# A change to a kernel

A Trainium2 kernel in Tile for eight cores. Each change is traced through the code before it is run; then its result is given, and at the end why.

## The reference

~~~python
import numpy as np
import jax
import jax.numpy as jnp
def _softmax(x, axis=-1):
    return jax.nn.softmax(x, axis=axis)
def _gelu(x):
    return jax.nn.gelu(x, approximate=True)
def _silu(x):
    return jax.nn.silu(x)
def _sigmoid(x):
    return jax.nn.sigmoid(x)
def _layernorm(x, axis=-1, eps=1e-05):
    m = jnp.mean(x, axis=axis, keepdims=True)
    v = jnp.var(x, axis=axis, keepdims=True)
    return (x - m) / jnp.sqrt(v + eps)
def _scatter_add(tgt, idx, src, axis=0):
    return tgt.at[idx].add(src)
def _segment_sum(src, seg, n):
    return jax.ops.segment_sum(src, seg, n)
kernel_name = 'mk_seq_postln_d1_jaxref_r8_c23313'
def setup_float32(seed: int=0):
    np.random.seed(seed)
    _w = jnp.asarray
    def _L0_attn_setup():
        import math
        import jax, jax.numpy as jnp
        import numpy as np
        B, C, D = (4, 256, 128)
        DQ = DV = 64
        H = 16
        key = jax.random.key(0)
        kx, kq, kk, kv, kw = jax.random.split(key, 5)
        x = jax.random.normal(kx, (B, C, D), dtype=jnp.float32)
        Q = jax.random.normal(kq, (DQ, D, H), dtype=jnp.float32) / math.sqrt(D)
        K = jax.random.normal(kk, (DQ, D, H), dtype=jnp.float32) / math.sqrt(D)
        V = jax.random.normal(kv, (DV, D, H), dtype=jnp.float32) / math.sqrt(D)
        W = jax.random.normal(kw, (D, DV, H), dtype=jnp.float32) / math.sqrt(DV)
        return {'x': x, 'Q': Q, 'K': K, 'V': V, 'W': W}
    _L0_attn_in = _L0_attn_setup()
    def _L0_ffn_setup():
        import jax, jax.numpy as jnp
        import numpy as np
        B, T, C, H, E, K = (4, 128, 128, 512, 8, 2)
        key = jax.random.key(0)
        ks = jax.random.split(key, 5)
        scale = 0.02
        return {'x': jax.random.normal(ks[0], (B, T, C), dtype=jnp.float32), 'Wg': jax.random.normal(ks[1], (C, E), dtype=jnp.float32) * scale, 'W1': jax.random.normal(ks[2], (E, C, H), dtype=jnp.float32) * scale, 'W3': jax.random.normal(ks[3], (E, C, H), dtype=jnp.float32) * scale, 'W2': jax.random.normal(ks[4], (E, H, C), dtype=jnp.float32) * scale}
    _L0_ffn_in = _L0_ffn_setup()
    _d = {'L0_attn_x': _L0_attn_in['x'], 'L0_attn_Q': _L0_attn_in['Q'], 'L0_attn_K': _L0_attn_in['K'], 'L0_attn_V': _L0_attn_in['V'], 'L0_attn_W': _L0_attn_in['W'], 'L0_ffn_Wg': _L0_ffn_in['Wg'], 'L0_ffn_W1': _L0_ffn_in['W1'], 'L0_ffn_W3': _L0_ffn_in['W3'], 'L0_ffn_W2': _L0_ffn_in['W2']}
    _x0 = _d['L0_attn_x']
    _d['L0_attn_x'] = jax.random.normal(jax.random.fold_in(jax.random.key(0), 1), (32, 256, 128), dtype=_x0.dtype)
    del _x0
    return _d
def reference_float32(L0_attn_x, L0_attn_Q, L0_attn_K, L0_attn_V, L0_attn_W, L0_ffn_Wg, L0_ffn_W1, L0_ffn_W3, L0_ffn_W2):
    def _L0_attn_ref(x, Q, K, V, W):
        import math
        import jax, jax.numpy as jnp
        import numpy as np
        B, C, D = (4, 256, 128)
        DQ = DV = 64
        H = 16
        d_query, d_embed, num_heads = Q.shape
        d_value = V.shape[0]
        sq = math.sqrt(d_query / d_embed)
        sv = math.sqrt(d_value / d_embed)
        q = jnp.einsum('qdh,bcd->bhcq', Q, x) * sq
        k = jnp.einsum('qdh,bcd->bhcq', K, x) * sq
        v = jnp.einsum('vdh,bcd->bhcv', V, x) * sv
        att = jnp.einsum('bhcq,bhCq->bhcC', q, k) / d_query
        T = x.shape[1]
        causal = jnp.arange(T)[:, None] >= jnp.arange(T)[None, :]
        att = jnp.where(causal, att, -jnp.inf)
        p = jax.nn.softmax(att, axis=-1)
        y = jnp.einsum('bhcC,bhCv->bhcv', p, v)
        z = jnp.einsum('dvh,bhcv->bcd', W, y) * (math.sqrt(d_embed / d_value) / num_heads)
        return z
    def _L0_ffn_ref(x, Wg, W1, W3, W2):
        import jax, jax.numpy as jnp
        import numpy as np
        B, T, C, H, E, K = (4, 128, 128, 512, 8, 2)
        Bb, Tt, Cc = x.shape
        x_flat = x.reshape(-1, Cc)
        logits = x_flat @ Wg
        probs = jax.nn.softmax(logits, axis=-1)
        top_w, top_idx = jax.lax.top_k(probs, K)
        top_w = top_w / jnp.sum(top_w, axis=-1, keepdims=True)
        combine = jnp.sum(jax.nn.one_hot(top_idx, E, dtype=x.dtype) * top_w[..., None], axis=1)
        h1 = jnp.einsum('nc,ech->neh', x_flat, W1)
        h3 = jnp.einsum('nc,ech->neh', x_flat, W3)
        hidden = jax.nn.silu(h1) * h3
        expert_out = jnp.einsum('neh,ehc->nec', hidden, W2)
        out = jnp.einsum('ne,nec->nc', combine, expert_out)
        return out.reshape(Bb, Tt, Cc)
    x = L0_attn_x
    x = _layernorm(x + _L0_attn_ref(x, L0_attn_Q, L0_attn_K, L0_attn_V, L0_attn_W), axis=-1)
    x = _layernorm(x + _L0_ffn_ref(x, L0_ffn_Wg, L0_ffn_W1, L0_ffn_W3, L0_ffn_W2), axis=-1)
    return x
_drawn_inputs = setup_float32
def setup_float32(seed=0):
    import zlib
    import numpy as np
    out = dict(_drawn_inputs(seed))
    spreads = {}
    factors = {'L0_attn_Q': 8.0,
     'L0_attn_K': 8.0,
     'L0_ffn_Wg': 7.786,
     'L0_ffn_W1': 6.866,
     'L0_ffn_W3': 6.826,
     'L0_ffn_W2': 6.834}
    for name, (base, spread) in spreads.items():
        noise = np.random.default_rng([zlib.crc32(name.encode()), seed]).standard_normal(out[name].shape)
        drawn = base * np.exp(spread * noise) if base else spread * noise
        out[name] = jnp.asarray(drawn.astype(out[name].dtype))
    for name, factor in factors.items():
        out[name] = (out[name] * factor).astype(out[name].dtype)
    return out
def setup_inputs():
    return {k: jnp.asarray(v).astype(jnp.bfloat16) for k, v in setup_float32(0).items()}
def reference(**inputs):
    out = reference_float32(**{k: v.astype(jnp.float32) for k, v in inputs.items()})
    return jax.tree.map(lambda v: v.astype(jnp.bfloat16), out)
~~~

## The kernel

This version passes the check below.

~~~python
from contextlib import ExitStack
import concourse.bass as bass
import concourse.tile as tile
from concourse import mybir
from concourse.kernels.custom_comms.operand import get_peer_info
from concourse.libnrt import PhysicalAddress, logical_to_physical_core_id
BF = mybir.dt.bfloat16
F16 = mybir.dt.float16
F32 = mybir.dt.float32
ACT = mybir.ActivationFunctionType
ALU = mybir.AluOpType
AX = mybir.AxisListType
H = 16
C = 104
def input_shard_spec():
    return {"L0_attn_x": (("core_a", "core_b", "hbm"), None, None)}
def kernel(tc, ins, outs):
    nc = tc.nc
    x_d, Q_d, K_d, V_d, W_d = (ins["L0_attn_" + k] for k in ("x", "Q", "K", "V", "W"))
    Wg_d, W1_d, W3_d, W2_d = (ins["L0_ffn_" + k] for k in ("Wg", "W1", "W3", "W2"))
    out_d = outs[0]
    with (
        tc.sbuf_pool(name="c", bufs=1) as cp,
        tc.sbuf_pool(name="w", bufs=3) as wp,
        tc.tile_pool(name="d", bufs=1, space=bass.MemoryType.DRAM) as dp,
        tc.psum_pool(name="ps", bufs=8) as ps,
        ExitStack() as stack,
    ):
        xtm = cp.tile([128, 8, 128], BF, name="xtm")
        xv = x_d[:, :, :].flatten_outer_dims().rearrange("(n p) d -> p n d", p=128)
        nc.sync.dma_start(out=xtm[:, 0:4], in_=xv[:, 0:4])
        qk = cp.tile([128, 2048], BF, name="qk")
        nc.sync.dma_start(out=qk[0:64, :], in_=Q_d[:, :, :].rearrange("q d h -> q (d h)"))
        nc.scalar.dma_start(out=qk[64:128, :], in_=K_d[:, :, :].rearrange("q d h -> q (d h)"))
        vn = cp.tile([64, 2048], BF, name="vn")
        nc.scalar.dma_start(out=vn[:], in_=V_d[:, :, :].rearrange("q d h -> q (d h)"))
        nc.sync.dma_start(out=xtm[:, 4:8], in_=xv[:, 4:8])
        wn = cp.tile([128, 1024], BF, name="wn")
        nc.sync.dma_start(out=wn[:], in_=W_d[:, :, :].rearrange("d v h -> d (v h)"))
        wg = cp.tile([128, 8], BF, name="wg")
        nc.sync.dma_start(out=wg[:], in_=Wg_d[:, :])
        w1 = cp.tile([128, 8, 512], BF, name="w1")
        w3 = cp.tile([128, 8, 512], BF, name="w3")
        w2 = cp.tile([128, 8, 4, 128], BF, name="w2")
        nc.sync.dma_start(out=w1[:], in_=W1_d[:, :, :].rearrange("e c h -> c e h"))
        nc.sync.dma_start(out=w3[:], in_=W3_d[:, :, :].rearrange("e c h -> c e h"))
        nc.sync.dma_start(out=w2[:], in_=W2_d[:, :, :].rearrange("e (j p) c -> p e j c", p=128))
        idf = cp.tile([128, 128], F32, name="idf")
        nc.gpsimd.memset(idf[:], 0.0)
        ident = nc.gpsimd.affine_select(out=idf[:], in_=idf[:], pattern=[[-1, 128]], compare_op=ALU.not_equal,
                                        fill=1.0, base=0, channel_multiplier=1)
        idb = cp.tile([128, 128], BF, name="idb")
        idh = cp.tile([128, 128], F16, name="idh")
        nc.vector.tensor_copy(idb[:], idf[:])
        nc.vector.tensor_copy(idh[:], idf[:])
        id16 = cp.tile([128, 128], BF, name="id16")
        nc.vector.tensor_scalar(id16[:], idf[:], 16.0, None, op0=ALU.mult)
        nhalf = cp.tile([128, 4], F32, name="nhalf")
        nc.vector.memset(nhalf[:], -0.5)
        every = [cp.tile([128, n, 7, 256], BF, name="every%d" % i) for i, n in enumerate((2, 1, 1))]
        for t in (every[0][:, 0], every[0][:, 1], every[1][:, 0], every[2][:, 0]):
            m = nc.gpsimd.memset(t.bitcast(F32), 0.0)
            tc.add_manual_dep(m.ins, ident.ins.name,
                              mybir.DependencyInfo(mybir.DependencyClass.NoSync, mybir.DependencyReason.DATA),
                              reason="the identity comes first")
        xT = cp.tile([128, 1024], BF, name="xT")
        qkw = cp.tile([128, 2, H, 64], BF, name="qkw")
        vw = cp.tile([128, H, 64], BF, name="vw")
        ww = cp.tile([128, 8, 128], BF, name="ww")
        wnp = cp.tile([128, H, 64], BF, name="wnp")
        def W_warm(n):
            pt = ps.tile([128, 128], F32, tag="s", name="pt")
            for _ in range(n):
                nc.tensor.matmul(pt[:], lhsT=idb[:], rhs=idb[:], start=True, stop=True)
        def W_x(hf):
            pt = ps.tile([128, 4, 128], BF, tag="s", name="pt")
            for t in range(4):
                nc.tensor.transpose(pt[:, t, :], xtm[:, 4 * hf + t, :], idb[:])
            nc.vector.tensor_copy(xT[:, 512 * hf:512 * hf + 512], pt[:].rearrange("p a b -> p (a b)"))
        def W_qk(h, n):
            qkv = qk[:].rearrange("p (d h) -> p h d", h=H)
            pt = ps.tile([128, n, 2, 64], BF, tag="s", name="pt")
            for i in range(n):
                nc.tensor.transpose(pt[:, i].rearrange("p a b -> p (a b)"), qkv[:, h + i, :], idb[:])
            nc.vector.tensor_copy(qkw[:, 0, h:h + n, :], pt[:, :, 0, :])
            nc.scalar.copy(qkw[:, 1, h:h + n, :], pt[:, :, 1, :])
        def W_v():
            vnv = vn[:].rearrange("p (d h) -> p h d", h=H)
            pt = ps.tile([128, 16, 64], BF, tag="s", name="pt")
            for i in range(16):
                nc.tensor.transpose(pt[:, i, :], vnv[:, i, :], idb[0:64, 0:64])
            nc.vector.tensor_copy(vw[:, 0:8, :], pt[:, 0:8, :])
            nc.any.tensor_copy(vw[:, 8:16, :], pt[:, 8:16, :])
        def W_wp(i):
            nc.gpsimd.tensor_copy(wnp[:, 4 * i:4 * i + 4, :], wn[:].rearrange("p (v h) -> p h v", h=H)[:, 4 * i:4 * i + 4, :])
        sel = cp.tile([128, 2, 2, 128], F16, name="sel")
        def W_sel(t):
            nc.gpsimd.memset(sel[:, t], 0.0)
            for n in range(2):
                nc.gpsimd.affine_select(out=sel[:, t, n], in_=sel[:, t, n], pattern=[[2, 128]],
                                        compare_op=ALU.not_equal, fill=1.0, base=n - 128 * t, channel_multiplier=-1)
        def W_w():
            pt = ps.tile([128, 8, 128], BF, tag="s", name="pt")
            for i in range(8):
                nc.tensor.transpose(pt[:, i, :], wnp[:, 2 * i:2 * i + 2, :].rearrange("p a b -> p (a b)"), idb[:])
            nc.any.tensor_copy(ww[:], pt[:])
        outv = out_d[:, :, :].rearrange("(r b) (p n) d -> p b r (n d)", p=128, b=4)
        outsb = cp.tile([128, 8, 128], BF, name="outsb")
        rl = cp.tile([128, 8, H], F32, name="rl")
        rk_all = cp.tile([128, 4, 2, 8], F16, name="rk_all")
        rs_all = cp.tile([128, 8], F32, name="rs_all")
        bad = cp.tile([128, 1], mybir.dt.int32, name="bad")
        flag = cp.tile([128, 32], BF, name="flag")
        def iota(shape, pattern, base, mult, dt, name):
            t = cp.tile([128] + shape, dt, name=name)
            nc.gpsimd.iota(t[:], pattern, base=base, channel_multiplier=mult, allow_small_or_imprecise_dtypes=True)
            return t
        i8 = iota([8], [[1, 8]], 0, 0, F32, "i8")
        ic = iota([C, 8], [[1, C], [0, 8]], 1, 0, F16, "ic")
        cmask = cp.tile([128, 128], F32, name="cmask")
        nc.gpsimd.memset(cmask[:], 0.0)
        nc.gpsimd.affine_select(out=cmask[:], in_=cmask[:], pattern=[[-1, 128]], compare_op=ALU.is_ge, fill=-3e38,
                                base=0, channel_multiplier=1)
        tri = cp.tile([128, 128], BF, name="tri")
        nc.gpsimd.memset(tri[:], 1.0)
        nc.gpsimd.affine_select(out=tri[:], in_=tri[:], pattern=[[1, 128]], compare_op=ALU.is_gt, fill=0.0, base=0,
                                channel_multiplier=-1)
        ones = cp.tile([128, 128], BF, name="ones")
        nc.vector.memset(ones[:], 1.0)
        slot = cp.tile([C, 1], F32, name="slot")
        nc.gpsimd.iota(slot[:], [[0, 1]], base=1, channel_multiplier=1, allow_small_or_imprecise_dtypes=True)
        rows = dp.tile([1, 4, 2, 2, 16, 64], F16, name="rows")
        again = dp.tile([128, 4, 7, 256], BF, name="again")
        flags = cp.tile([128, 8, 32], BF, name="flags")
        nc.gpsimd.memset(flags[:], 0.0)
        cc = stack.enter_context(tc.collective(replica_groups=[list(range(8))], shared_outs=[t[:] for t in every] + [flags[:], again[:]],
                                               sems=6))
        def gather(bs, sems, every):
            for arm in tc.SwitchCoreId([mybir.EngineType.Pool], n=256):
                rank = arm.logical % 8
                base = arm.logical - rank
                pas = [PhysicalAddress.from_phys(logical_to_physical_core_id(base + r, arm.node_id_4), node_id=arm.node_id_4)
                       for r in range(8)]
                assert pas[rank].phys == arm.pa.phys
                if rank == 0:
                    tot = sum(bin(get_peer_info(pas[r], pas[0]).peer_dma_mask).count("1") for r in range(1, 8))
                    cc.wait_entry_barrier(synchronizes=[every[:]])
                    cc.wait_inc(cc.sems[sems], tot * len(bs), acquire=[every[:]])
                else:
                    pi = get_peer_info(arm.pa, pas[0])
                    if every is again:
                        for b in bs:
                            nc.gpsimd.dma_start(
                                out=again[:, b], in_=outsb[:, 2 * b:2 * b + 2, :].rearrange("p a b -> p (a b)")
                                .unsqueeze(1).to_broadcast([128, 7, 256]))
                    for b in bs:
                        cc.remote_dma(every[:, b - bs[0], rank - 1, :], outsb[:, 2 * b:2 * b + 2, :].rearrange("p a b -> p (a b)"),
                                      remote_sem=cc.sems[sems], pid=pi.peer_pid,
                                      routing_id=pi.peer_routing_id, dma_engine_mask=pi.peer_dma_mask)
            for b in bs:
                nc.scalar.dma_start(out=outv[:, b, 0], in_=outsb[:, 2 * b:2 * b + 2, :].rearrange("p a b -> p (a b)"))
                nc.sync.dma_start(out=outv[:, b, 1:8], in_=every[:, b - bs[0]])
        groups = [[]]
        def phase(inst):
            groups[-1].append(inst)
            if len(groups) > 1:
                for p in groups[-2]:
                    tc.add_manual_dep(inst.ins, p.ins.name,
                                      mybir.DependencyInfo(mybir.DependencyClass.NoSync, mybir.DependencyReason.DATA),
                                      reason="keep the activation table")
        tiny = cp.tile([128, 1], F32, name="tiny")
        nc.vector.memset(tiny[:], 0.0)
        def new_phase(func):
            groups.append([])
            phase(nc.scalar.activation(tiny[:], tiny[:], func))
        epst = cp.tile([128, 1], F32, name="epst")
        nc.vector.memset(epst[:], 1e-5)
        def layernorm_last(r, dst):
            st = wp.tile([128, 2, 6], F32, tag="st", name="st")
            mv = wp.tile([128, 2, 2], F32, tag="mv", name="mv")
            rs = wp.tile([128, 2], F32, tag="rs", name="rs")
            for i in range(2):
                nc.vector.bn_stats(st[:, i, :], r[:, i, :])
                nc.vector.bn_aggr(mv[:, i, :], st[:, i, :])
            nc.scalar.activation(rs[:], mv[:, :, 1], ACT.Abs_reciprocal_sqrt, bias=epst[:])
            for i in range(2):
                nc.vector.tensor_scalar(dst[:, i, :], r[:, i, :], mv[:, i, 0:1], rs[:, i:i + 1],
                                        op0=ALU.subtract, op1=ALU.mult)
        def layernorm(r, dst, n, eps, rs=None):
            st = wp.tile([128, n, 6], F32, tag="st", name="st")
            mv = wp.tile([128, n, 2], F32, tag="mv", name="mv")
            for i in range(n):
                nc.vector.bn_stats(st[:, i, :], r[:, i, :])
            for i in range(n):
                nc.vector.bn_aggr(mv[:, i, :], st[:, i, :])
            if rs is None:
                rs = wp.tile([128, n], F32, tag="rs", name="rs")
            nc.vector.tensor_scalar(rs[:, 0:n], mv[:, :, 1], eps, None, op0=ALU.add)
            nc.gpsimd.tensor_tensor(rs[:, 0:n], rs[:, 0:n], nhalf[:, 0:n], op=ALU.pow)
            for i in range(n):
                nc.vector.tensor_scalar(dst[:, i, :], r[:, i, :], mv[:, i, 0:1], rs[:, i:i + 1],
                                        op0=ALU.subtract, op1=ALU.mult)
        qkTs, vs = {}, {}
        def start_half(hf):
            qkTs[hf] = wp.tile([128, 2, 8, 512], F16, tag="qkT", name="qkT", bufs=2)
            vs[hf] = wp.tile([128, 4, H, 65], F16, tag="v", name="v", bufs=2)
            nc.gpsimd.memset(vs[hf][:, :, :, 64:65], 1.0)
        def P_qk(hf, p, w):
            pj = ps.tile([128, 512], F32, tag="s", name="pj")
            nc.tensor.matmul(pj[:], lhsT=qkw[:, w, 2 * p:2 * p + 2, :].rearrange("p a b -> p (a b)"),
                             rhs=xT[:, 512 * hf:512 * hf + 512], start=True, stop=True)
            nc.any.tensor_copy(qkTs[hf][:, w, p, :], pj[:])
        def P_v(hf, t, g):
            pj = ps.tile([128, 8, 64], F32, tag="s", name="pj")
            nc.tensor.matmul(pj[:].rearrange("p a b -> p (a b)"),
                             lhsT=xT[:, 512 * hf + 128 * t:512 * hf + 128 * t + 128],
                             rhs=vw[:, 8 * g:8 * g + 8, :].rearrange("p a b -> p (a b)"),
                             start=True, stop=True)
            nc.any.tensor_copy(vs[hf][:, t, 8 * g:8 * g + 8, 0:64], pj[:])
        D = {}
        def S(b, p):
            d = D.setdefault(b, {})
            if p == 0:
                d["y"] = wp.tile([128, 2, H, 64], F16, tag="y", name="y", bufs=2)
            qkT = qkTs[b // 2]
            o = 256 * (b % 2)
            s = [ps.tile([128, 512], F32, tag="s", name="s") for _ in range(2)]
            for j in range(2):
                q = qkT[64 * j:64 * j + 64, 0, p, :]
                k = qkT[64 * j:64 * j + 64, 1, p, :]
                nc.tensor.matmul(s[j][:, 0:256], lhsT=k[:, o:o + 128], rhs=q[:, o:o + 256], start=True, stop=True)
                nc.tensor.matmul(s[j][:, 256:384], lhsT=k[:, o + 128:o + 256], rhs=q[:, o + 128:o + 256],
                                 start=True, stop=True)
            e = wp.tile([128, 2, 3, 128], BF, tag="e", name="e", bufs=6)
            for j in range(2):
                phase(nc.scalar.activation(e[:, j].rearrange("p b c -> p (b c)"), s[j][:, 0:384], ACT.Exp,
                                           scale=0.5 / 64))
            nc.gpsimd.affine_select(out=e[:, :, 0:3:2, :], in_=e[:, :, 0:3:2, :],
                                    pattern=[[0, 2], [0, 2], [1, 128]], compare_op=ALU.is_ge,
                                    fill=0.0, base=0, channel_multiplier=-1)
            d["e", p] = e
        def V(b, p):
            d = D[b]
            e, v, vt = d["e", p], vs[b // 2], 2 * (b % 2)
            yp = ps.tile([128, 2, 2, 65], F32, tag="s", name="yp")
            for j in range(2):
                hh = 2 * p + j
                nc.tensor.matmul(yp[:, 0, j, :], lhsT=e[:, j, 0, :], rhs=v[:, vt, hh, :], start=True, stop=True)
                nc.tensor.matmul(yp[:, 1, j, :], lhsT=e[:, j, 1, :], rhs=v[:, vt, hh, :], start=True, stop=False)
                nc.tensor.matmul(yp[:, 1, j, :], lhsT=e[:, j, 2, :], rhs=v[:, vt + 1, hh, :],
                                 start=False, stop=True)
            rr = rl[:, 2 * b:2 * b + 2, 2 * p:2 * p + 2]
            nc.vector.reciprocal(rr, yp[:, :, :, 64])
            nc.vector.tensor_tensor(d["y"][:, :, 2 * p:2 * p + 2, :], yp[:, :, :, 0:64],
                                    rr.unsqueeze(3).to_broadcast([128, 2, 2, 64]), op=ALU.mult)
        def T(b, qt):
            pt = ps.tile([128, 8, 128], F16, tag="s", name="pty")
            for p in range(8):
                nc.tensor.transpose(pt[:, p, :],
                                    D[b]["y"][:, qt, 2 * p:2 * p + 2, :].rearrange("p a b -> p (a b)"), idh[:])
            D[b]["yT", qt] = wp.tile([128, 8, 128], F16, tag="yT", name="yT", bufs=2)
            if b == 3:
                nc.scalar.copy(D[b]["yT", qt][:], pt[:])
            else:
                nc.vector.tensor_copy(D[b]["yT", qt][:], pt[:])
        def Z(b, qt):
            if qt == 0:
                D[b]["r1"] = ps.tile([128, 2, 128], F32, tag="s", name="r1")
            r1 = D[b]["r1"]
            nc.tensor.matmul(r1[:, qt, :], lhsT=id16[:], rhs=xtm[:, 2 * b + qt, :], start=True, stop=False)
            for p in range(8):
                nc.tensor.matmul(r1[:, qt, :], lhsT=D[b]["yT", qt][:, p, :], rhs=ww[:, p, :], start=False,
                                 stop=(p == 7))
            if qt == 1:
                D[b]["x1"] = wp.tile([128, 2, 128], F16, tag="x1", name="x1", bufs=4)
                with tc.high_priority():
                    layernorm(r1, D[b]["x1"], 2, 256e-5, rs_all[:, 2 * b:2 * b + 2])
        def R1(b):
            with tc.high_priority():
                R1_(b)
        def R1_(b):
            d = D[b]
            d["x1T"] = wp.tile([128, 2, 128], F16, tag="x1T", name="x1T", bufs=2)
            pt = ps.tile([128, 2, 128], F16, tag="s", name="ptx")
            for t in range(2):
                nc.tensor.transpose(pt[:, t, :], d["x1"][:, t, :], idh[:])
            nc.vector.tensor_copy(d["x1T"][:], pt[:])
        def R2(b):
            with tc.high_priority():
                R2_(b)
        def R2_(b):
            d = D[b]
            lg = ps.tile([128, 2, 8], F32, tag="s", name="lg")
            for t in range(2):
                nc.tensor.matmul(lg[:, t, :], lhsT=d["x1T"][:, t, :], rhs=wg[:], start=True, stop=True)
            m8 = wp.tile([128, 2, 8], F32, tag="m8", name="m8")
            ix = wp.tile([128, 2, 8], mybir.dt.uint32, tag="ix", name="ix")
            for t in range(2):
                nc.vector.max_with_indices(m8[:, t, :], ix[:, t, :], lg[:, t, :])
            oh = wp.tile([128, 2, 2, 8], F32, tag="oh", name="oh")
            nc.vector.tensor_tensor(oh[:], i8[:].unsqueeze(1).unsqueeze(1).to_broadcast([128, 2, 2, 8]),
                                    ix[:, :, 0:2].unsqueeze(3).to_broadcast([128, 2, 2, 8]), op=ALU.is_equal)
            mk = wp.tile([128, 2, 8], BF, tag="mk", name="mk")
            nc.vector.tensor_tensor(mk[:], oh[:, :, 0, :], oh[:, :, 1, :], op=ALU.add)
            d["mk"], d["m8"], d["oh"] = mk, m8, oh
        def R3(b):
            with tc.high_priority():
                R3_(b)
        def R3_(b):
            d = D[b]
            mk = d["mk"]
            cu = ps.tile([128, 2, 8], F32, tag="s", name="cu")
            nc.tensor.matmul(cu[:, 0, :], lhsT=tri[:], rhs=mk[:, 0, :], start=True, stop=True)
            nc.tensor.matmul(cu[:, 1, :], lhsT=tri[:], rhs=mk[:, 1, :], start=True, stop=False)
            nc.tensor.matmul(cu[:, 1, :], lhsT=ones[:], rhs=mk[:, 0, :], start=False, stop=True)
            rk = rk_all[:, b]
            nc.vector.scalar_tensor_tensor(rk, cu[:], 1.0, mk[:], op0=ALU.add, op1=ALU.mult)
            pm = wp.tile([128, 2, C, 8], F16, tag="pm", name="pm", bufs=2)
            for t in range(2):
                nc.vector.tensor_tensor(pm[:, t], ic[:], rk[:, t:t + 1, :].to_broadcast([128, C, 8]),
                                        op=ALU.is_equal)
            d["pm"] = pm
        def R4(b):
            with tc.high_priority():
                R4_(b)
        def R4_(b):
            d = D[b]
            m8, oh, pm = d["m8"], d["oh"], d["pm"]
            df = wp.tile([128, 2, 1], F32, tag="df", name="df")
            nc.vector.tensor_tensor(df[:], m8[:, :, 0:1], m8[:, :, 1:2], op=ALU.subtract)
            nc.scalar.activation(df[:], df[:], ACT.Tanh, scale=0.5)
            gg = wp.tile([128, 2, 2], F32, tag="gg", name="gg")
            nc.vector.tensor_scalar(gg[:, :, 0:1], df[:], 0.5, 0.5, op0=ALU.mult, op1=ALU.add)
            nc.vector.tensor_scalar(gg[:, :, 1:2], df[:], -0.5, 0.5, op0=ALU.mult, op1=ALU.add)
            og = wp.tile([128, 2, 2, 8], F32, tag="og", name="og")
            nc.vector.tensor_tensor(og[:].rearrange("p a b c -> p (a b) c"),
                                    oh[:].rearrange("p a b c -> p (a b) c"),
                                    gg[:].rearrange("p a b -> p (a b)").unsqueeze(2).to_broadcast([128, 4, 8]),
                                    op=ALU.mult)
            rc = wp.tile([128, 2, 8, 2], F16, tag="rc", name="rc", bufs=2)
            nc.vector.tensor_copy(rc[:, 0].rearrange("p e t -> p t e"), rk_all[:, b])
            nc.vector.tensor_tensor(rc[:, 1].rearrange("p e t -> p t e"), og[:, :, 0, :], og[:, :, 1, :], op=ALU.add)
            d["rc"] = rc
        def N(b):
            d = D[b]
            pt = ps.tile([32, 128], F16, tag="s", name="ptr")
            nc.tensor.transpose(pt[:], d["rc"][:].rearrange("p a b c -> p (a b c)"), idh[:])
            rt = wp.tile([32, 2, 64], F16, tag="rt", name="rt", bufs=2)
            nc.vector.tensor_copy(rt[:], pt[:].rearrange("r (q n) -> r n q", n=2))
            for a in range(2):
                nc.sync.dma_start(out=rows[0, b, a].rearrange("n r q -> r n q"), in_=rt[16 * a:16 * a + 16])
            d["rb"] = wp.tile([C, 2, 2, 8, 128], F16, tag="rb", name="rb", bufs=2)
            nc.sync.dma_start(out=d["rb"][:].rearrange("p a n e t -> p (a n e t)"),
                              in_=rows[:, b].rearrange("o a n r q -> o (a n r q)").to_broadcast([C, 4096]))
        def O(b, n):
            m = D[b]["rb"][:, 0, n]
            nc.vector.tensor_scalar(m, m, slot[:], None, op0=ALU.is_equal)
        def Q(b, k):
            n, e = k // 4, 2 * (k % 4)
            rb = D[b]["rb"]
            nc.gpsimd.tensor_tensor(rb[:, 0, n, e:e + 2], rb[:, 0, n, e:e + 2], rb[:, 1, n, e:e + 2], op=ALU.mult)
        def X(b):
            d = D[b]
            d["xgT"] = wp.tile([128, 8, C], F16, tag="xgT", name="xgT", bufs=3)
            d["eos"] = wp.tile([C, 8, 128], BF, tag="eos", name="eos", bufs=3)
            for g in range(2):
                xp = ps.tile([128, 4 * C], F32, tag="s", name="xp")
                for t in range(2):
                    nc.tensor.matmul(xp[:], lhsT=d["x1"][:, t, :],
                                     rhs=d["pm"][:, t, C // 2 * g:C // 2 * g + C // 2, :].rearrange("p a b -> p (a b)"),
                                     start=(t == 0), stop=(t == 1))
                nc.any.tensor_copy(d["xgT"][:, :, C // 2 * g:C // 2 * g + C // 2],
                                   xp[:].rearrange("p (c e) -> p e c", e=8))
        def Hs(b, e):
            d = D[b]
            hp = [ps.tile([128, 4 * C], F32, tag="s", name="hp") for _ in range(2)]
            for i, w in enumerate((w1, w3)):
                for j in range(4):
                    nc.tensor.matmul(hp[i][:, C * j:C * j + C], lhsT=w[:, e, 128 * j:128 * j + 128],
                                     rhs=d["xgT"][:, e, :], start=True, stop=True)
            sl = wp.tile([128, 4 * C], BF, tag="sl", name="sl")
            phase(nc.scalar.activation(sl[:], hp[0][:], ACT.Silu))
            hid = wp.tile([128, 4 * C], BF, tag="hid", name="hid", bufs=4)
            nc.vector.tensor_tensor(hid[:], sl[:], hp[1][:], op=ALU.mult)
            d["hid", e] = hid
        def E(b, e):
            d = D[b]
            if e % 4 == 0 or (b == 3 and e == 7):
                d["eo"] = ps.tile([C, 4, 128], F32, tag="s", name="eo")
            for j in range(4):
                nc.tensor.matmul(d["eo"][:, e % 4, :], lhsT=d["hid", e][:, C * j:C * j + C], rhs=w2[:, e, j, :],
                                 start=(j == 0), stop=(j == 3))
            if b == 3 and e == 6:
                with tc.high_priority():
                    nc.vector.tensor_copy(d["eos"][:, 4:7, :], d["eo"][:, 0:3, :])
            elif b == 3 and e == 7:
                with tc.high_priority():
                    nc.vector.tensor_copy(d["eos"][:, 7, :], d["eo"][:, 3, :])
            elif e % 4 == 3:
                nc.any.tensor_copy(d["eos"][:, e - 3:e + 1, :], d["eo"][:])
        def Cm(b, part):
            d = D[b]
            if part == 0:
                d["cm"] = ps.tile([128, 2, 128], F32, tag="s", name="cm")
            cm = d["cm"]
            for t in range(2):
                for k in range(2 if part == 0 else 0):
                    nc.tensor.matmul(cm[:, t, :], lhsT=sel[:, k, t, :], rhs=d["x1"][:, k, :],
                                     start=(t == 0 and k == 0), stop=False, skip_group_check=True)
                for e in ((0, 1, 2, 3), (4, 5, 6, 7), (4, 5, 6), (7,))[part]:
                    nc.tensor.matmul(cm[:, t, :], lhsT=d["rb"][:, 0, t, e, :], rhs=d["eos"][:, e, :],
                                     start=False, stop=(t == 1 and e == 7), skip_group_check=True)
            if part == 1:
                with tc.high_priority():
                    layernorm(cm, outsb[:, 2 * b:2 * b + 2, :], 2, 1e-5)
            if part == 3:
                layernorm_last(cm, outsb[:, 2 * b:2 * b + 2, :])
        def pipeline(first, items, second, extra, lag, double=range(0)):
            n, k = len(items), 0
            while k < n + lag:
                steps = range(k, min(k + (2 if k in double else 1), n + lag))
                for i in steps:
                    if i < n:
                        first(*items[i])
                for i in steps:
                    for f in extra.get(i, []):
                        f()
                for i in steps:
                    if i >= lag:
                        second(*items[i - lag])
                k = steps[-1] + 1
        def L(f, *a):
            return lambda: f(*a)
        def join(*ds):
            out = {}
            for d in ds:
                for k, v in d.items():
                    out.setdefault(k, []).extend(v)
            return out
        def spread(fs, n):
            return {i: fs[len(fs) * i // n:len(fs) * (i + 1) // n] for i in range(n)}
        def pairs(bs):
            return [(b, p) for b in bs for p in range(8)]
        def check():
            n = 8 * H
            fl = cp.tile([128, n + 8 + 64], BF, name="fl")
            lo = cp.tile([128, n], F32, name="lo")
            rlv = rl[:].rearrange("p a b -> p (a b)")
            nc.vector.tensor_scalar(lo[:], rlv, 1e-30, None, op0=ALU.is_ge)
            nc.vector.scalar_tensor_tensor(fl[:, 0:n], rlv, 1e30, lo[:], op0=ALU.is_le, op1=ALU.mult)
            nc.vector.tensor_scalar(fl[:, n:n + 8], rs_all[:], 1e-15, None, op0=ALU.is_ge)
            nc.vector.tensor_scalar(fl[:, n + 8:], rk_all[:].rearrange("p a b c -> p (a b c)"), float(C), None,
                                    op0=ALU.is_le)
            tot = cp.tile([128, 1], BF, name="tot")
            with nc.allow_low_precision("counts to 200, exact in bf16"):
                nc.vector.tensor_reduce(tot[:], fl[:], axis=AX.X, op=ALU.add)
            pa = ps.tile([128, 512], F32, tag="s", name="pa")
            pb = ps.tile([128, 512], F32, tag="s", name="pb")
            for t in (pa, pb):
                nc.tensor.matmul(t[:, 511:512], lhsT=ones[:], rhs=tot[:], start=True, stop=True)
            D["psum"] = pa, pb
            nc.vector.tensor_scalar(flag[:], pa[:, 511:512].to_broadcast([128, 32]), 128 * (n + 72) - 0.5, None,
                                    op0=ALU.is_lt)
        def share():
            cc.remote_dma_broadcast_einops(flags[:], flag[:], remote_sem=cc.sems[4], repeat="R p f -> S p R f")
            cc.wait_inc(cc.sems[4], 16, acquire=[flags[:]])
            nc.vector.tensor_reduce(bad[:], flags[:, :, 0], axis=AX.X, op=ALU.max)
        def safe(b, pa, pb):
            def tile_(shape, dt, name):
                return wp.tile(shape, dt, tag="safe_" + name, name="safe_" + name, bufs=1)
            tok = slice(256 * b, 256 * b + 256)
            vy = wp.tile([128, 2, 2, 1024], F32, tag="qkT", name="vy", bufs=2)
            v = vy[:, 0]
            y = vy[:, 1].rearrange("p a (h d) -> p a h d", h=H)
            for t in range(2):
                for g in range(2):
                    pj = pa[:, 0:512]
                    nc.tensor.matmul(pj, lhsT=xT[:, 256 * b + 128 * t:256 * b + 128 * t + 128],
                                     rhs=vw[:, 8 * g:8 * g + 8, :].rearrange("p a b -> p (a b)"),
                                     start=True, stop=True)
                    nc.vector.tensor_copy(v[:, t, 512 * g:512 * g + 512], pj)
            for h in range(H):
                qk_ = tile_([64, 2, 256], F32, "qk")
                for w in range(2):
                    pj = pa[0:64, 0:256]
                    nc.tensor.matmul(pj, lhsT=qkw[:, w, h, :], rhs=xT[:, tok], start=True, stop=True)
                    nc.vector.tensor_copy(qk_[:, w, :], pj)
                for t in range(2):
                    n = 128 * (t + 1)
                    sp = pb[:, 0:256]
                    nc.tensor.matmul(sp[:, 0:n], lhsT=qk_[:, 0, 128 * t:128 * t + 128], rhs=qk_[:, 1, 0:n],
                                     start=True, stop=True)
                    sc = tile_([128, 256], F32, "sc")
                    if t:
                        nc.vector.tensor_scalar(sc[:, 0:128], sp[:, 0:128], 0.5 / 64, None, op0=ALU.mult)
                    nc.vector.scalar_tensor_tensor(sc[:, n - 128:n], sp[:, n - 128:n], 0.5 / 64, cmask[:],
                                                   op0=ALU.mult, op1=ALU.add)
                    mx = tile_([128, 1], F32, "mx")
                    nc.vector.tensor_reduce(mx[:], sc[:, 0:n], axis=AX.X, op=ALU.max)
                    nc.vector.tensor_scalar(sc[:, 0:n], sc[:, 0:n], mx[:], None, op0=ALU.subtract)
                    pe = tile_([128, 256], F32, "pe")
                    nc.scalar.activation(pe[:, 0:n], sc[:, 0:n], ACT.Exp)
                    l = tile_([128, 1], F32, "l")
                    nc.vector.tensor_reduce(l[:], pe[:, 0:n], axis=AX.X, op=ALU.add)
                    nc.vector.reciprocal(l[:], l[:])
                    pT = tile_([128, 2, 128], F32, "pT")
                    yp = pb[:, 256:320]
                    for k in range(t + 1):
                        pt = pa[:, 256:384]
                        nc.tensor.transpose(pt, pe[:, 128 * k:128 * k + 128], idf[:])
                        nc.vector.tensor_copy(pT[:, k, :], pt)
                    for k in range(t + 1):
                        nc.tensor.matmul(yp, lhsT=pT[:, k, :], rhs=v[:, k, 64 * h:64 * h + 64],
                                         start=(k == 0), stop=(k == t))
                    nc.vector.tensor_scalar(y[:, t, h, :], yp, l[:], None, op0=ALU.mult)
            ww32 = tile_([128, 8, 128], F32, "ww")
            nc.vector.tensor_copy(ww32[:], ww[:])
            wg32 = tile_([128, 8], F32, "wg")
            nc.vector.tensor_copy(wg32[:], wg[:])
            x1 = tile_([128, 2, 128], F32, "x1")
            x1T = tile_([128, 2, 128], F32, "x1T")
            x1Tb = tile_([128, 256], BF, "x1Tb")
            r = tile_([128, 2, 128], F32, "r")
            cbs = tile_([128, 2, 8], F32, "cb")
            for t in range(2):
                yT = tile_([128, 8, 128], F32, "yT")
                for p in range(8):
                    pt = pa[:, 256:384]
                    nc.tensor.transpose(pt, y[:, t, 2 * p:2 * p + 2, :].rearrange("p a b -> p (a b)"), idf[:])
                    nc.vector.tensor_copy(yT[:, p, :], pt)
                z = pa[:, 384:512]
                for p in range(8):
                    nc.tensor.matmul(z, lhsT=yT[:, p, :], rhs=ww32[:, p, :], start=(p == 0), stop=(p == 7))
                nc.vector.scalar_tensor_tensor(r[:, t, :], z, 1.0 / 16, xtm[:, 2 * b + t, :],
                                               op0=ALU.mult, op1=ALU.add)
            layernorm(r, x1, 2, 1e-5)
            for t in range(2):
                pt = pa[:, 256:384]
                nc.tensor.transpose(pt, x1[:, t, :], idf[:])
                nc.vector.tensor_copy(x1T[:, t, :], pt)
                nc.vector.tensor_copy(x1Tb[:, 128 * t:128 * t + 128], pt)
                lg = pb[:, 320:328]
                nc.tensor.matmul(lg, lhsT=x1T[:, t, :], rhs=wg32[:], start=True, stop=True)
                m8 = tile_([128, 8], F32, "m8")
                ix = tile_([128, 8], mybir.dt.uint32, "ix")
                nc.vector.max_with_indices(m8[:], ix[:], lg)
                oh = tile_([128, 2, 8], F32, "oh")
                nc.vector.tensor_tensor(oh[:], i8[:].unsqueeze(1).to_broadcast([128, 2, 8]),
                                        ix[:, 0:2].unsqueeze(2).to_broadcast([128, 2, 8]), op=ALU.is_equal)
                df = tile_([128, 1], F32, "df")
                nc.vector.tensor_tensor(df[:], m8[:, 0:1], m8[:, 1:2], op=ALU.subtract)
                nc.scalar.activation(df[:], df[:], ACT.Tanh, scale=0.5)
                gg = tile_([128, 2], F32, "gg")
                nc.vector.tensor_scalar(gg[:, 0:1], df[:], 0.5, 0.5, op0=ALU.mult, op1=ALU.add)
                nc.vector.tensor_scalar(gg[:, 1:2], df[:], -0.5, 0.5, op0=ALU.mult, op1=ALU.add)
                nc.vector.tensor_scalar(oh[:, 0, :], oh[:, 0, :], gg[:, 0:1], None, op0=ALU.mult)
                nc.vector.scalar_tensor_tensor(cbs[:, t, :], oh[:, 1, :], gg[:, 1:2], oh[:, 0, :],
                                               op0=ALU.mult, op1=ALU.add)
            r2 = tile_([128, 2, 128], F32, "r2")
            nc.vector.tensor_copy(r2[:], x1[:])
            for e in range(8):
                hid = tile_([128, 4, 256], BF, "hid")
                for j in range(4):
                    hp = [pa[:, 0:256], pa[:, 256:512]]
                    for i, w in enumerate((w1, w3)):
                        nc.tensor.matmul(hp[i], lhsT=w[:, e, 128 * j:128 * j + 128], rhs=x1Tb[:],
                                         start=True, stop=True)
                    sl = tile_([128, 256], BF, "sl")
                    nc.scalar.activation(sl[:], hp[0], ACT.Silu)
                    nc.vector.tensor_tensor(hid[:, j, :], sl[:], hp[1], op=ALU.mult)
                for t in range(2):
                    eo = pb[:, 384:512]
                    for j in range(4):
                        nc.tensor.matmul(eo, lhsT=hid[:, j, 128 * t:128 * t + 128], rhs=w2[:, e, j, :],
                                         start=(j == 0), stop=(j == 3))
                    nc.vector.scalar_tensor_tensor(r2[:, t, :], eo, cbs[:, t, e:e + 1], r2[:, t, :],
                                                   op0=ALU.mult, op1=ALU.add)
            sel32 = tile_([128, 2, 2, 128], F32, "sel")
            nc.vector.tensor_copy(sel32[:], sel[:])
            for n in range(2):
                z = pa[:, 256 + 128 * n:384 + 128 * n]
                for t in range(2):
                    nc.tensor.matmul(z, lhsT=sel32[:, t, n, :], rhs=r2[:, t, :], start=(t == 0), stop=(t == 1))
                nc.vector.tensor_copy(r[:, n, :], z)
            layernorm(r, outsb[:, 2 * b:2 * b + 2, :], 2, 1e-5)
        def guard():
            rv = nc.values_load(bad[0:1, 0:1], min_val=0, max_val=1)
            with tc.If(rv > 0, preferred_fallthrough_block=False):
                for b in range(4):
                    safe(b, *D["psum"])
                gather([0, 1, 2, 3], 5, again)
        def gates(b, step, n):
            return {step + i: [L(Q, b, n * i + k) for k in range(n)] for i in range(8 // n)}
        with tc.manual_schedule(engines={mybir.EngineType.PE, mybir.EngineType.Pool}):
            new_phase(ACT.Exp)
            start_half(0)
            start_half(1)
            W_warm(20)
            W_x(0)
            W_qk(0, 4)
            P_qk(0, 0, 0)
            P_qk(0, 0, 1)
            W_qk(4, 8)
            P_qk(0, 1, 0)
            P_qk(0, 1, 1)
            qk2 = {p: [L(P_qk, 0, p, 0), L(P_qk, 0, p, 1)] for p in range(8)}
            p1 = [L(P_qk, 1, p, w) for p in range(8) for w in range(2)]
            v1 = [L(P_v, 1, t, g) for g in range(2) for t in range(4)]
            p1 = p1[0:4] + v1[0:2] + p1[4:8] + v1[2:4] + p1[8:12] + v1[4:6] + p1[12:16] + v1[6:8]
            pipeline(S, pairs(range(4)), V, join({
                0: qk2[2], 1: [L(W_v)] + qk2[3], 2: [L(P_v, 0, 0, 0), L(P_v, 0, 1, 0), L(W_qk, 12, 4)] + qk2[4],
                3: qk2[5] + [L(P_v, 0, 0, 1)], 4: qk2[6] + [L(P_v, 0, 1, 1)], 5: qk2[7] + [L(W_x, 1)],
                6: [L(P_v, 0, 2, 0), L(P_v, 0, 3, 0)], 10: [L(W_w)], 9: [L(W_sel, 0)], 11: [L(W_sel, 1)], 7: [L(P_v, 0, 2, 1), L(P_v, 0, 3, 1)],
                12: [L(T, 0, 0), L(T, 0, 1)], 13: [L(Z, 0, 0)], 14: [L(Z, 0, 1)], 18: [L(R1, 0)], 19: [L(R2, 0)],
                21: [L(R3, 0), L(R4, 0)], 23: [L(N, 0), L(X, 0)], 33: [L(O, 0, 0), L(O, 0, 1)]}, {
                20: [L(T, 1, 0), L(T, 1, 1)], 21: [L(Z, 1, 0)], 22: [L(Z, 1, 1)], 26: [L(R1, 1)], 27: [L(R2, 1)],
                29: [L(R3, 1), L(R4, 1)], 31: [L(N, 1), L(X, 1)]}, {
                28: [L(T, 2, 0)], 29: [L(T, 2, 1)], 30: [L(Z, 2, 0)], 31: [L(Z, 2, 1)]},
                {4 + i: [L(W_wp, i)] for i in range(4)}, {7 + i: p1[3 * i // 2:3 * (i + 1) // 2] for i in range(16)}), lag=3, double=range(0, 0))
            new_phase(ACT.Silu)
            pipeline(Hs, pairs(range(4)), E, join(gates(0, 0, 2), gates(1, 6, 2), gates(2, 14, 2), gates(3, 22, 2), {
                1: [L(R1, 2)], 2: [L(T, 3, 0), L(R2, 2)], 3: [L(T, 3, 1), L(Z, 3, 0)],
                6: [L(R3, 2), L(R4, 2)], 4: [], 5: [L(Z, 3, 1), L(O, 1, 0), L(O, 1, 1)], 8: [L(N, 2)], 11: [L(X, 2)],
                8: [L(N, 2), L(Cm, 0, 0)], 9: [L(R1, 3)], 10: [L(R2, 3)],
                13: [L(R3, 3), L(R4, 3), L(O, 2, 0), L(O, 2, 1)], 12: [L(Cm, 0, 1)], 15: [L(N, 3)], 17: [L(X, 3)]}, {
                16: [L(Cm, 1, 0)], 20: [L(Cm, 1, 1)],
                21: [lambda: gather([0, 1], 0, every[0]), L(O, 3, 0), L(O, 3, 1)],
                22: [L(check)], 24: [L(Cm, 2, 0)], 27: [L(Cm, 2, 1)],
                28: [L(share), lambda: gather([2], 1, every[1])], 33: [L(Cm, 3, 0)]}), lag=3)
            Cm(3, 2)
            new_phase(ACT.Abs_reciprocal_sqrt)
            Cm(3, 3)
        gather([3], 2, every[2])
        guard()
~~~

## The check

Each version is built for the chip and then run in the instruction-level simulator with its race detector on. The run must end, and the outputs must be finite and agree with the reference within bounds. A version can fail by a data race, a semaphore race, a deadlock, NaN or inf, wrong values, a read of memory that it has not written, or a refusal by the build. The simulator fills memory that was never written with NaN and refuses most reads of bytes that still belong to an earlier tile. Tile gives a tile its slot at its first write; tiles of one tag take their slots in the order in which the code first writes them, while other ready work may be reordered; a deadlock over slots is found when the kernel is built.

## Change 1, to the kernel above

~~~diff
--- before.py
+++ after.py
@@ -349,8 +349,14 @@
             nc.vector.tensor_copy(rt[:], pt[:].rearrange("r (q n) -> r n q", n=2))
             for a in range(2):
                 nc.sync.dma_start(out=rows[0, b, a].rearrange("n r q -> r n q"), in_=rt[16 * a:16 * a + 16])
-            d["rb"] = wp.tile([C, 2, 2, 8, 128], F16, tag="rb", name="rb", bufs=2)
-            nc.sync.dma_start(out=d["rb"][:].rearrange("p a n e t -> p (a n e t)"),
+            if b < 2:
+                rb = wp.tile([C, 2, 2, 8, 128], F16, tag="rb", name="rb", bufs=2)
+                d["rb"] = rb[:]
+            else:
+                rb = wp.tile([128, 4, H, 65], F16, tag="v", name="v", bufs=2)
+                d["rb"] = rb[:].rearrange("p a b c -> p (a b c)")[0:C, 0:4096].rearrange(
+                    "p (a n e t) -> p a n e t", a=2, n=2, e=8)
+            nc.sync.dma_start(out=d["rb"].rearrange("p a n e t -> p (a n e t)"),
                               in_=rows[:, b].rearrange("o a n r q -> o (a n r q)").to_broadcast([C, 4096]))
         def O(b, n):
             m = D[b]["rb"][:, 0, n]
@@ -612,20 +618,20 @@
                 3: qk2[5] + [L(P_v, 0, 0, 1)], 4: qk2[6] + [L(P_v, 0, 1, 1)], 5: qk2[7] + [L(W_x, 1)],
                 6: [L(P_v, 0, 2, 0), L(P_v, 0, 3, 0)], 10: [L(W_w)], 9: [L(W_sel, 0)], 11: [L(W_sel, 1)], 7: [L(P_v, 0, 2, 1), L(P_v, 0, 3, 1)],
                 12: [L(T, 0, 0), L(T, 0, 1)], 13: [L(Z, 0, 0)], 14: [L(Z, 0, 1)], 18: [L(R1, 0)], 19: [L(R2, 0)],
-                21: [L(R3, 0), L(R4, 0)], 23: [L(N, 0), L(X, 0)], 33: [L(O, 0, 0), L(O, 0, 1)]}, {
+                21: [L(R3, 0), L(R4, 0)], 23: [L(N, 0), L(X, 0)], 32: [L(O, 0, 0)]}, {
                 20: [L(T, 1, 0), L(T, 1, 1)], 21: [L(Z, 1, 0)], 22: [L(Z, 1, 1)], 26: [L(R1, 1)], 27: [L(R2, 1)],
                 29: [L(R3, 1), L(R4, 1)], 31: [L(N, 1), L(X, 1)]}, {
                 28: [L(T, 2, 0)], 29: [L(T, 2, 1)], 30: [L(Z, 2, 0)], 31: [L(Z, 2, 1)]},
                 {4 + i: [L(W_wp, i)] for i in range(4)}, {7 + i: p1[3 * i // 2:3 * (i + 1) // 2] for i in range(16)}), lag=3, double=range(0, 0))
             new_phase(ACT.Silu)
-            pipeline(Hs, pairs(range(4)), E, join(gates(0, 0, 2), gates(1, 6, 2), gates(2, 14, 2), gates(3, 22, 2), {
-                1: [L(R1, 2)], 2: [L(T, 3, 0), L(R2, 2)], 3: [L(T, 3, 1), L(Z, 3, 0)],
-                6: [L(R3, 2), L(R4, 2)], 4: [], 5: [L(Z, 3, 1), L(O, 1, 0), L(O, 1, 1)], 8: [L(N, 2)], 11: [L(X, 2)],
-                8: [L(N, 2), L(Cm, 0, 0)], 9: [L(R1, 3)], 10: [L(R2, 3)],
-                13: [L(R3, 3), L(R4, 3), L(O, 2, 0), L(O, 2, 1)], 12: [L(Cm, 0, 1)], 15: [L(N, 3)], 17: [L(X, 3)]}, {
-                16: [L(Cm, 1, 0)], 20: [L(Cm, 1, 1)],
-                21: [lambda: gather([0, 1], 0, every[0]), L(O, 3, 0), L(O, 3, 1)],
-                22: [L(check)], 24: [L(Cm, 2, 0)], 27: [L(Cm, 2, 1)],
+            pipeline(Hs, pairs(range(4)), E, join(gates(0, 0, 1), gates(1, 8, 1), gates(2, 16, 1), gates(3, 24, 1), {
+                1: [L(R1, 2)], 2: [L(T, 3, 0), L(R2, 2)], 3: [L(T, 3, 1), L(Z, 3, 0), L(O, 0, 1)],
+                5: [L(Z, 3, 1)], 6: [L(R3, 2), L(R4, 2), L(O, 1, 0)], 8: [L(Cm, 0, 0)], 9: [L(R1, 3)], 10: [L(R2, 3), L(N, 2)],
+                11: [L(X, 2), L(O, 1, 1)], 12: [L(Cm, 0, 1)], 13: [L(R3, 3), L(R4, 3)], 15: [L(O, 2, 0)],
+                17: [L(N, 3), L(X, 3)]}, {
+                16: [L(Cm, 1, 0)], 18: [L(O, 2, 1)], 19: [L(Cm, 1, 1)],
+                20: [lambda: gather([0, 1], 0, every[0])], 23: [L(check), L(O, 3, 0)],
+                24: [L(Cm, 2, 0)], 26: [L(O, 3, 1)], 27: [L(Cm, 2, 1)],
                 28: [L(share), lambda: gather([2], 1, every[1])], 33: [L(Cm, 3, 0)]}), lag=3)
             Cm(3, 2)
             new_phase(ACT.Abs_reciprocal_sqrt)
~~~

### Trace

1. The diff, hunk by hunk.
 - `N`: for `b < 2`, `rb` stays in tag `rb` (bufs 2). For b = 2, 3 it is a `[128, 4, H, 65]` F16 tile of tag `v` (bufs 2), viewed as `[C, 2, 2, 8, 128]`. `d["rb"]` becomes a view, and the load DMA drops its `[:]`.
 - First pipeline: `O(0,0)` goes from 33 to 32, and `O(0,1)` leaves.
 - Second pipeline: `gates` spread one Q per step, starting at 0, 8, 16, 24. The `O` calls are split. `N(2)` moves 8→10, `N(3)` 15→17, `Cm(1,1)` 20→19, the first `gather` 21→20, `check` 22→23.

2. Shape of the new view. `rb[:].rearrange("p a b c -> p (a b c)")` gives 4·16·65 = 4160 columns. `[0:C, 0:4096]` keeps 4096 = 2·2·8·128, so t is 128. The row is contiguous, so merging it again for the DMA gives `[104, 4096]`, which matches the broadcast source. The extent stays inside the 4160-column row, so no access runs past the tensor. All partitions come from dim 0, as the Trainium skill's SBUF page requires.

3. Users of the view. `O` takes `D[b]["rb"][:, 0, n]`, `Q` takes `rb[:, 0, n, e:e + 2]`, and `Cm` takes `d["rb"][:, 0, t, e, :]`. All three index a 5-dimensional object, and an AP slices the same way as a tile. Dtype (F16), start partition (0) and engines (DVE, Pool, PE) are unchanged. Pool touches SBUF only. `O` has one tensor input plus `slot`, both from partition 0.

4. Space. Tag `v` keeps shape `[128,4,16,65]`, 8320 bytes per slot, two slots. Tag `rb` keeps 8192 bytes and two slots. There is no growth.

5. Slot turnover in tag `v`. First writes in code order are `vs[0]`, `vs[1]` (memsets in `start_half`), then rb(2) at second-pipeline step 10 and rb(3) at step 17. Can rb(2) overwrite a live `vs[0]`? Its readers are `V(0,*)` and `V(1,*)`; the last, `V(1,7)`, is item 15 with lag 3, so first-pipeline step 18. `vs[1]` is last read by `V(3,7)`, item 31, at step 34, the final step of that pipeline. Both precede `N(2)` and `N(3)` on PE, whose order is manual. Tile's release depends on all accessors, so the DMA waits for those matmuls. No read of `vs` is traced after either slot is given away, and `safe` takes tag `qkT` for its own `v`. This closes both the race and the slot cycle.

6. Bytes never written. The DMA fills partitions 0..103, columns 0..4095; every reader is confined to that view. The leftover columns 4096..4159 and partitions 104..127 are not read.

7. Order of `O`, `Q`, `Cm` for b = 0. `gates(0,0,1)` places `Q(0,k)` at step k, with n = k // 4. Q(0,0..3) need `O(0,0)`, now traced in the first pipeline at 32 after `N(0)` at 23. Q(0,4) runs at step 4; `O(0,1)` is at step 3. Q(0,7) is at 7 with n=1, e=6. `Cm(0,0)` at 8 reads both t with e 0..3, and `Cm(0,1)` at 12 the rest. E(0,3) runs at 3+3 = 6 and writes `eos[0:4]`; E(0,7) runs at 10. Every write is traced before its read.

8. b = 1. Q(1,k) at 8+k. `O(1,0)` at 6 and `O(1,1)` at 11; Q(1,4) is at 12. Q(1,7) at 15, `Cm(1,0)` at 16. Does moving `Cm(1,1)` to 19 outrun E(1,7)? That is item 15, step 18; extras of step 19 come after all of step 18, so its `eos` copy is already traced.

9. b = 2 and 3. `N(2)` 10, `O(2,0)` 15, Q(2,0) 16, `O(2,1)` 18, Q(2,4) 20, Q(2,7) 23, `Cm(2,0)` 24, E(2,7) 26, `Cm(2,1)` 27. `N(3)` 17, `O(3,0)` 23, Q(3,0) 24, `O(3,1)` 26, Q(3,4) 28, Q(3,7) 31, `Cm(3,0)` 33; E(3,3) is at 30. `Cm(3,2)` and `Cm(3,3)` follow the pipeline. No gate multiplies before its comparison.

10. Remaining dependencies of the shifted work. R4(2) at 6 makes `rc` before `N(2)` at 10; R4(3) at 13 precedes `N(3)` at 17. `rc` has two buffers: rc(2) takes the slot read by `N(0)`, rc(3) that read by `N(1)`, both earlier. `X(2)` at 11 follows R3(2) at 6 and precedes Hs(2,0) at 16; `X(3)` at 17 precedes Hs(3,0) at 24 and takes the `xgT` slot last read by Hs(0,7) at 7. R1(2)/R2(2), T(3), Z(3) keep their steps. The old dict's duplicate key 8 kept only its later list, and the new one has no lost `N(2)`, which sits at 10.

11. PSUM slots. Tiles held open across PE steps are `r1` (3 to 5), one `eo`, one `cm`, and `pa`/`pb` from step 23. From 24 that is `pa`, `pb`, `cm`, `eo`: four of eight, leaving four for `hp` pairs, with at most one more `eo` at E(3,7). `cm(1)` is held for less time than before. No PE instruction needs a slot whose release lies behind it.

12. Pool order around the moved gather. At step 20 the list is Q(2,4), then the gather. On rank 0 Pool blocks until the peers send b = 0 and 1. Could a peer need something rank 0 holds back? Peers send after `Cm(1,1)`'s layernorm, whose `pow` is at step 19 on their own Pool, before the gather. Behind that gather, rank 0 is needed by others only in `share` at 28. Q(2,5) onward on rank 0 merely waits. Thus no cross-core cycle. Semaphore order remains 0, 4, 1, 2, and 5 conditionally; counts are untouched, as `bs` is the same.

13. `check` at 23 reads `rk_all` (R3(3) at 13), `rl` and `rs_all` (Z(3,1) at 5): all written. `share` stays at 28.

14. Weighing. The riskiest new access is the DMA that loads rb(2) and rb(3) over old `v` slots; it closes because `V(1,7)` and `V(3,7)` are the last accessors and the release waits for them. The next riskiest is Q against O, whose steps leave at least one step each time. One residual doubt is that `d["rb"]` holds only a view after `rb` leaves scope, but releases follow recorded accesses. The forecast is a pass.

Verdict before the run: it passes the check (chance of passing: 88 in 100).

### Result

The version passed the check.

## Why change 1 passed

A near version gave wrong values:

~~~text
AssertionError: relative error 2.126373e-01 > 2e-2
assert 0.21263729066731188 < 0.02
~~~

From that version to this one:

~~~diff
--- before.py
+++ after.py
@@ -350,6 +350,12 @@
             for a in range(2):
                 nc.sync.dma_start(out=rows[0, b, a].rearrange("n r q -> r n q"), in_=rt[16 * a:16 * a + 16])
-            d["rb"] = wp.tile([C, 2, 2, 8, 128], F16, tag="rb", name="rb", bufs=2)
-            nc.sync.dma_start(out=d["rb"][:].rearrange("p a n e t -> p (a n e t)"),
+            if b < 2:
+                rb = wp.tile([C, 2, 2, 8, 128], F16, tag="rb", name="rb", bufs=2)
+                d["rb"] = rb[:]
+            else:
+                rb = wp.tile([128, 4, H, 65], F16, tag="v", name="v", bufs=2)
+                d["rb"] = rb[:].rearrange("p a b c -> p (a b c)")[0:C, 0:4096].rearrange(
+                    "p (a n e t) -> p a n e t", a=2, n=2, e=8)
+            nc.sync.dma_start(out=d["rb"].rearrange("p a n e t -> p (a n e t)"),
                               in_=rows[:, b].rearrange("o a n r q -> o (a n r q)").to_broadcast([C, 4096]))
         def O(b, n):
@@ -620,5 +626,5 @@
             new_phase(ACT.Silu)
             pipeline(Hs, pairs(range(4)), E, join(gates(0, 0, 1), gates(1, 8, 1), gates(2, 16, 1), gates(3, 24, 1), {
-                1: [L(R1, 2)], 2: [L(T, 3, 0), L(R2, 2)], 3: [L(T, 3, 1), L(Z, 3, 0)], 4: [L(O, 0, 1)],
+                1: [L(R1, 2)], 2: [L(T, 3, 0), L(R2, 2)], 3: [L(T, 3, 1), L(Z, 3, 0), L(O, 0, 1)],
                 5: [L(Z, 3, 1)], 6: [L(R3, 2), L(R4, 2), L(O, 1, 0)], 8: [L(Cm, 0, 0)], 9: [L(R1, 3)], 10: [L(R2, 3), L(N, 2)],
                 11: [L(X, 2), L(O, 1, 1)], 12: [L(Cm, 0, 1)], 13: [L(R3, 3), L(R4, 3)], 15: [L(O, 2, 0)],
~~~

The easiest place to break was the order of `O` before `Q` on each half of `rb`. `O` turns rank rows into a 0/1 mask in place (`ALU.is_equal` against `slot`), and `Q` multiplies that mask by the gates in place. Tile keeps the order in which the code traces them, so tracing order decides.

`pipeline` runs each step's list in order, and `join(gates(0, 0, 1), ...)` puts the gate calls first. `gates(0, 0, 1)` places `Q(0, 4)` at step 4, and it touches `rb[:, 0, 1, 0:2]`.

The near version had `4: [L(O, 0, 1)]`, so `Q(0, 4)` came first. Ranks were multiplied by gates, then compared with integer slots. Gated ranks generally miss every slot, and a match would lose its gate. The contributions of experts 0 and 1 for the n = 1 tokens of b = 0 were therefore spoilt, with finite numbers: relative error 0.2126. `check` tests `rl`, `rs_all` and `rk_all`, not `rb`, so the fallback would not see it.

Here `3: [..., L(O, 0, 1)]` puts the comparison one step earlier. The other pairs also keep `O` first. The move of `rb` to tag `v` does not bear on that error. The rule comes from the code; the message gives only the size of the error.

On a chip. No chip run of this version is shown, and a pass in the simulator leaves that open.

The trace in hindsight. The forecast was right; step 7 decided it, with `O(0,1)` at step 3 and `Q(0,4)` at 4. It did not say that `join` puts gates first within a step, which makes an equal step fatal.

Two sentences of step 12 are false: "On rank 0 Pool blocks until the peers send" and "Q(2,5) onward on rank 0 merely waits". `cc.wait_inc(..., acquire=[every[:]])` without `block_collective=True` only declares a count and holds no engine; rank 0's later reads of `every`, the `nc.sync` output DMA, wait. Its conclusion of no cross-core cycle survives.

The pass settles, in the simulator, step 14's doubt about keeping only a view, and the reuse of the `v` slots.

To carry over. When in-place steps are rescheduled through a merged step table, check each producer and consumer pair for equal steps, and read the merge order there: with `join`, the dictionary listed first runs first.
